# Transformer block with layer norm, sliding-window rotary attention and feed-forward

A Trainium2 kernel in raw Bass for eight cores, and a series of changes to it. Each change is traced through the code, then its result is given.

Each of eight cores handles 2048 tokens of its own and 512 tokens of context, as 20 tiles of 128 rows. Every engine program but GpSimd's, which runs its own load loops, walks the one list `PLAN` and runs only the events it knows, and semaphores order the engines. For a tile, `LS` takes statistics on VectorE, `LC` normalises on ScalarE, `LT` transposes on TensorE into `psS` or `psTO`, and `LD` copies the result into `ln1T`. `P` events project keys, values and queries in quarters into the four banks of `psA` and `psB`, `RA` and `RD` evict and rotate them, and the attention, output projection and feed-forward events follow. The prologue interleaves the first tiles with the first projections, while GpSimd loads weights into `wr` and the sync queue loads rows into `xb`.

## The inputs

The reference program's inputs, by name, type and shape, before any split over the cores:

~~~text
L0_attn_x: float32 [2, 8192, 2048]
L0_attn_Wq: float32 [2048, 2048]
L0_attn_Wk: float32 [2048, 2048]
L0_attn_Wv: float32 [2048, 2048]
L0_attn_Wo: float32 [2048, 2048]
L0_ffn_W0: float32 [8192, 2048]
L0_ffn_bias0: float32 [8192]
L0_ffn_W1: float32 [2048, 8192]
L0_ffn_bias1: float32 [2048]
~~~

## The kernel

This version passes the check below. Parts that the changes do not touch are left out, as marked.

~~~python
import numpy as np
import ml_dtypes
from contextlib import ExitStack
import concourse.bass as bass
import concourse.mybir as mybir
from concourse.bass_utils import run_bass_kernel_spmd
F32 = mybir.dt.float32
BF16 = mybir.dt.bfloat16
U16 = mybir.dt.uint16
AF = mybir.ActivationFunctionType
OP = mybir.AluOpType
BF = ml_dtypes.bfloat16
B, S, D, H, HD, WIN = 2, 8192, 2048, 16, 128, 512
TOWN = 2048
CTX = TOWN + WIN
DFF = 8192
SCALE = float(HD) ** -0.5
NEGM = -1.0e9
EPS = 1e-5
NU = 8
NT1 = CTX // 128
NT2 = TOWN // 128
NPROJ = 28 * NU
NITEM = NPROJ + 4 * NT2
NSTEP = 32 * NU
NGRP = NSTEP // 4
WR1 = 8
WR2 = 5
NKC, NVC, NQC = 6, 6, 4
KB = 1024
def proj_items():
    items = []
    for u in range(NU):
        for b in range(5):
            items += [("K", u, b, 0), ("K", u, b, 1), ("V", u, b, 0), ("V", u, b, 1)]
            if b:
                items += [("Q", u, b, 0), ("Q", u, b, 1)]
    for t in range(NT2):
        items += [("Y", t, fc, 0) for fc in range(4)]
    return items
ITEMS = proj_items()
ITEM_AT = {it: k for k, it in enumerate(ITEMS)}
LAST_OF_BLOCK = {(u, b): max(k for k, it in enumerate(ITEMS[:NPROJ]) if it[1:3] == (u, b))
                 for u in range(NU) for b in range(5)}
ROPES = [k for k, it in enumerate(ITEMS) if it[0] in "KQ"]
ROPE_NO = {k: r for r, k in enumerate(ROPES)}
VS = [k for k, it in enumerate(ITEMS) if it[0] == "V"]
V_NO = {k: r for r, k in enumerate(VS)}
DREL = [k for k, it in enumerate(ITEMS) if it[0] != "V"]
DREL_NO = {k: r for r, k in enumerate(DREL)}
def step_of(i):
    u, r = divmod(i, 32)
    qb, r = divmod(r, 8)
    hh, qc = divmod(r, 4)
    return u, qb, hh, qc
def last_step(u, qb):
    return (u * 4 + qb) * 8 + 7
def step_slot(i):
    u, r = divmod(i, 32)
    if u == 0:
        pos = 23 + r * 23 / 32
    elif u == 1:
        pos = 46 + r * 6 / 8
    else:
        pos = 28 * u + 14 + r * 7 / 8
    return int(4 * pos)
def tiles_of_block(b, turns):
    k0, k1, v0 = (ITEM_AT[(kind, 0, b, x)] for kind, x in (("K", 0), ("K", 1), ("V", 0)))
    ev = []
    for j in range(4):
        ev += [("P", k0, j), ("P", k1, j)] + turns[j]
        ev += [("P", v0 + j // 2, 2 * (j % 2)), ("P", v0 + j // 2, 2 * (j % 2) + 1)]
        if j == 1:
            ev.append(("RA", v0))
    return ev
def prologue():
    def p(k, qs=range(4)):
        return [("P", k, q) for q in qs]
    def turn(t):
        ev = [("LT", t), ("LD", t)]
        if t + 1 < NT1:
            ev.append(("LC", t + 1))
        if t + 2 < NT1:
            ev.append(("LS", t + 2))
        return ev
    ev = [("X", t) for t in range(4)] + [("TB", 0)] + [("X", t) for t in range(4, 8)]
    ev += [("TB", 1), ("X", 8), ("X", 9), ("TB", 2)] + [("X", t) for t in range(10, 14)]
    ev += [("TB", 3)] + [("X", t) for t in range(14, 18)] + [("TB", 4), ("X", 18), ("X", 19),
                                                            ("MSK", 0)]
    ev += [("LS", 0), ("LC", 0), ("LS", 1), ("LT", 0), ("WU", 20, 1), ("LC", 1), ("LD", 0),
           ("LS", 2), ("LT", 1), ("WU", 28, 2), ("LC", 2), ("LD", 1), ("LS", 3), ("LT", 2),
           ("WU", 28, 3), ("LC", 3), ("LD", 2), ("LT", 3), ("LD", 3)]
    ev += p(0) + [("RA", 0)] + p(1) + [("RA", 1), ("RD", 0)]
    ev += p(2, (0, 1)) + p(3, (0, 1)) + [("RD", 1), ("LS", 4)] + p(2, (2, 3)) + [("RA", 2)]
    ev += [("LC", 4), ("LS", 5)] + p(3, (2, 3)) + [("RA", 3), ("WU", 44, 4)] + turn(4)
    ev += tiles_of_block(1, [[("WU", 8, 5)] + turn(5), [("WU", 8, 6)] + turn(6)[:-1],
                             [("WU", 8, 7), ("LT", 7), ("LD", 7), ("LS", 8)], []])
    ev += [("RA", 4), ("RD", 4), ("RA", 5), ("RD", 5), ("LC", 8), ("LS", 9), ("RA", 7)]
    ev += p(8) + turn(8) + [("RA", 8)] + p(9) + [("RD", 8), ("RA", 9), ("RD", 9)]
    ev += tiles_of_block(2, [turn(9), turn(10), turn(11), turn(12)])
    ev += [("RA", 10), ("RD", 10), ("RA", 11), ("RD", 11), ("RA", 13)]
    ev += p(14) + [("RA", 14)] + p(15, (0,)) + turn(13) + p(15, (1, 2, 3))
    ev += [("RD", 14), ("RA", 15), ("RD", 15)]
    ev += tiles_of_block(3, [turn(14), turn(15), turn(16), turn(17)])
    ev += [("RA", 16), ("RD", 16), ("RA", 17), ("RD", 17), ("RA", 19)]
    ev += p(20, (0, 1)) + turn(18) + p(20, (2, 3)) + [("RA", 20)] + p(21, (0,)) + turn(19)
    ev += p(21, (1, 2, 3))
    return ev
def plan():
    at = {}
    for i in range(NSTEP):
        h = step_slot(i)
        assert h not in at
        at[h] = i
    for d in range(4):
        at[step_slot(NSTEP - 1) + 4 * (d + 1)] = NSTEP + d
    ev = prologue()
    blocks = {4 * LAST_OF_BLOCK[(u, b)] + 4: 5 * u + b for u in range(NU) for b in range(5)}
    turn = {}
    outs = {}
    lnr = {4 * (NPROJ + 4 * t + 4) + 1: t for t in range(NT2 - 1)}
    lnp = {4 * (NPROJ + 4 * t + 4) + 2 * j + 2: (t, j) for t in range(NT2 - 1) for j in range(4)}
    lt2 = []
    for h in range(88, 4 * NITEM):
# ... lines 125 to 141 left out
        if i is not None:
            if 2 <= i <= NSTEP + 1:
                ev.append(("N", i - 2))
            if 3 <= i <= NSTEP + 2:
                turn[h + 1] = i - 3
            if i >= 7 and (i - 7) % 4 == 0:
                outs[h + 1] = (i - 7) // 4
        if h in blocks and blocks[h] + 2 < 5 * NU:
            ev.append(("TB", blocks[h] + 2))
        ev.append(("P", k, q))
        if h in turn:
            ev.append(("T", turn[h]))
        if h in outs:
            ev.append(("O", outs[h]))
# ... lines 156 to 159 left out
        if ITEMS[k][0] == "Y" and q == 3:
# ... lines 161 to 163 left out
            if w % 4 == 2 and w >= 6:
                lt2.append(("T2", (w - 6) // 4, 1))
        if lt2 and h not in turn and h - 1 not in turn:
            ev.append(lt2.pop(0))
    ev += lt2
# ... lines 169 to 176 left out
PLAN = plan()
T_USE = {}
P_DONE = {}
for _e in PLAN:
    if _e[0] in ("T", "T2"):
        T_USE[_e] = len(T_USE)
    if _e[0] == "P" and _e[2] == 3:
        P_DONE[_e[1]] = len(P_DONE) + 1
def evicted(k):
    if ITEMS[k][0] == "V":
        return "sVev", V_NO[k] + 1
    return "sDrel", DREL_NO[k] + 1
def f2_order():
    order = [(t, n) for t in range(8) for n in range(8)]
    order += [(t, n) for n in range(8, 56) for t in range(8)]
    order += [(t, n) for t in range(8) for n in range(56, 64)]
    return order
F2_ORDER = f2_order()
def f2_piece_end(fc_no, q):
    if q >= 14:
        return "sF2", 8 * fc_no + 8
    return "sW1", 13 * fc_no + max(q, 1)
def ring2(j):
    half, r = divmod(j, 128)
    if r < 64:
        return half, "w0", r, 0
    return half, "w1", (r - 64) // 16, (r - 64) % 16
def ring2_end(j):
    half, kind, a, q = ring2(j)
    if kind == "w0":
        return "sF1", 64 * half + a + 1
    return f2_piece_end(4 * half + a, q)
def build_nc():
    nc = bass.Bass("TRN2", target_bir_lowering=False, dynamic_dma_scratch_size=16384)
    def dram_in(name, shape, dtype=F32):
        return nc.dram_tensor(name, shape, dtype, kind="ExternalInput").ap()
# ... lines 213 to 221 left out
    hal_in = dram_in("hal", [128, 1])
    idm_in = dram_in("idm", [128, 128], BF16)
    o_sp = nc.dram_tensor("o_sp", [4, 128, 8192], BF16, kind="Internal").ap()
    y_sp = nc.dram_tensor("y_sp", [TOWN, D], F32, kind="Internal").ap()
    l2_sp = nc.dram_tensor("l2_sp", [2, 128, 8, 2048], BF16, kind="Internal").ap()
    out = nc.dram_tensor("out", [TOWN, D], F32, kind="ExternalOutput").ap()
    base = (nc.sbuf_base + 63) // 64 * 64
    def sb(name, cols, dtype, kb):
        return nc.alloc_sbuf_tensor_at(name, [128, cols], dtype, offset=base + int(kb * KB))
# ... lines 231 to 254 left out
    l2T = sb("l2T", 8 * 2048, BF16, 140)
    g = [sb(f"g{n}", 1024, BF16, 2 * n if n < 56 else 188 + 2 * (n - 56)) for n in range(64)]
    b1t = sb("b1t", D, F32, 132)
    yb = [sb(f"yb{j}", 512, F32, 172 + 2 * j) for j in range(8)]
    idm = sb("idm_s", 128, BF16, 204)
    bias0 = sb("bias0_s", 64, F32, 204.25)
    eps_t = sb("eps_t", 1, F32, 204.5)
# ... lines 262 to 271 left out
    with ctx:
        e = ctx.enter_context
        psA = e(nc.psum_tensor("psA", [128, 1024], F32))
        psB = e(nc.psum_tensor("psB", [128, 1024], F32))
        psS = e(nc.psum_tensor("psS", [128, 1024], F32))
        psTO = e(nc.psum_tensor("psTO", [128, 1024], F32))
        wide = [psA, psB, psS, psTO]
        psS16 = psS.bitcast(BF16)
        psT16 = psTO.bitcast(BF16)
        def bank(n):
            return wide[n // 2][:, (n % 2) * 512:(n % 2) * 512 + 512]
        names = (["sIdm", "sEps", "sB0", "sMsk", "sHal", "sHm", "sSt", "sAl", "sLn", "sLT", "sLda", "sLdb",
                  "sP", "sVev", "sDrel", "sE2", "sRp", "sKQ", "sS", "sMka", "sTtr", "sE", "sRec",
                  "sNrm", "sT", "sTc", "sTri", "sO", "sOe", "sYa", "sYs", "sLp", "sF1", "sGel",
                  "sF2", "sW1", "sFe", "sB1", "sBd", "sL2ld"]
                 + [f"sX{j}" for j in range(4)] + [f"sTab{j}" for j in range(2)]
                 + [f"sWr{j}" for j in range(WR1)] + [f"sWf{j}" for j in range(WR2)]
                 + [f"sWo{j}" for j in range(4)] + [f"sOst{j}" for j in range(2)]
                 + [f"sOT{j}" for j in range(2)] + [f"sXy{j}" for j in range(3)]
                 + [f"sYst{j}" for j in range(3)] + [f"sL2s{j}" for j in range(2)]
                 + [f"sYb{j}" for j in range(8)] + [f"sOut{j}" for j in range(8)])
        sem = {n: e(nc.semaphore(n)) for n in names}
        def chunk_end(u, b):
            return last_step(u, min(b, 3))
        with nc.Block() as blk:
            @blk.gpsimd
            def _(p):
                for j in range(6 * NU):
                    u, r = divmod(j, 6)
                    if j == 0:
                        p.wait_ge(sem["sX2"], 16)
                    if j == 4:
                        p.wait_ge(sem["sX2"], 32)
                    if j in (6, 7):
                        p.wait_ge(sem["sSt"], 12 + j)
                    if j >= WR1:
                        uo, ro = divmod(j - WR1, 6)
                        kind = ("K", "K", "V", "V", "Q", "Q")[ro]
                        which = (0, 1, 1, 1, 0, 1)[ro]
                        p.wait_ge(sem["sP"], ITEM_AT[(kind, uo, 4, which)] + 1)
                    p.dma_start(wr[j % WR1][:], wqkv[j, :, :]).then_inc(sem[f"sWr{j % WR1}"], 16)
                for fc in range(4):
                    p.wait_ge(sem["sP"], LAST_OF_BLOCK[(NU - 1, fc)] + 1)
                    for q in range(4):
                        p.dma_start(wo[fc][:, q * 2048:(q + 1) * 2048],
                                    wo_r[4 * fc + q, :, :]).then_inc(sem[f"sWo{fc}"], 16)
                p.wait_ge(sem["sO"], NGRP)
                for j in range(256):
                    half, kind, a, q = ring2(j)
                    if j < WR2:
                        p.wait_ge(sem["sP"], NPROJ + 24 + 8 * j)
                    else:
                        name, value = ring2_end(j - WR2)
                        p.wait_ge(sem[name], value)
                    src = w0_r[a, :, :] if kind == "w0" else w1_r[16 * a + q, :, :]
                    p.dma_start(wf[j % WR2][:], src).then_inc(sem[f"sWf{j % WR2}"], 16)
            @blk.sync
            def _(s):
                s.dma_start(idm[:], idm_in).then_inc(sem["sIdm"], 16)
                yload = [0]
                def ost_done(grp):
                    for j in range(2):
                        n = (grp - j) // 2 + 1
                        if n > 0:
                            s.wait_ge(sem[f"sOst{j}"], 16 * n)
                def load_yb(ei):
                    half, r = divmod(ei, 32)
                    fc, t = divmod(r, 8)
                    if ei >= 8:
                        s.wait_ge(sem[f"sOut{t}"], 16 * (ei // 8))
                    row = (half * 8 + t) * 128
                    s.dma_start(yb[t][:], y_sp[row:row + 128, fc * 512:(fc + 1) * 512]
                                ).then_inc(sem[f"sYb{t}"], 16)
                for ev in PLAN:
                    if ev[0] == "X":
                        t = ev[1]
                        if t >= 4:
                            s.wait_ge(sem["sLn"], t - 3)
                        if t in (4, 8):
                            s.wait_ge(sem[f"sWr{t // 2}"], 16)
                        s.dma_start(xb[t % 4][:], x_ctx[t * 128:(t + 1) * 128, :]
                                    ).then_inc(sem[f"sX{t % 4}"], 16)
                    elif ev[0] == "TB":
                        n = ev[1]
                        if n >= 2:
                            uo, bo = divmod(n - 2, 5)
                            lastk = max(k for k in ROPES if k <= LAST_OF_BLOCK[(uo, bo)])
                            s.wait_ge(sem["sKQ"], ROPE_NO[lastk] + 1)
                        s.dma_start(tab[n % 2][:], tab_in[n % 5, :, :]
                                    ).then_inc(sem[f"sTab{n % 2}"], 16)
                    elif ev[0] == "MSK":
                        s.wait_ge(sem["sLn"], NT1 - 1)
                        s.dma_start(msk[:], msk_in).then_inc(sem["sMsk"], 16)
                        s.dma_start(hal[:], hal_in).then_inc(sem["sHal"], 16)
                        s.dma_start(bias0[:], bias0_t).then_inc(sem["sB0"], 16)
                    elif ev[0] == "O":
                        gi = ev[1]
                        u, qb, hh, _q = step_of(4 * gi)
# ... lines 370 to 377 left out
                    elif ev[0] == "P" and ev[2] == 0:
                        k = ev[1]
                        w = k - NPROJ
                        if w == -4:
                            s.wait_ge(sem["sP"], LAST_OF_BLOCK[(NU - 2, 4)] + 1)
                            s.dma_start(yt[0][:], x_ctx[WIN:WIN + 128, :]
                                        ).then_inc(sem["sXy0"], 16)
                        if w == -2:
                            s.wait_ge(sem["sP"], ITEM_AT[("K", NU - 1, 4, 1)] + 1)
                            s.dma_start(yt[1][:], x_ctx[WIN + 128:WIN + 256, :]
                                        ).then_inc(sem["sXy1"], 16)
                        if w == 1:
                            s.wait_ge(sem["sP"], NPROJ)
                            s.dma_start(yt[2][:], x_ctx[WIN + 256:WIN + 384, :]
                                        ).then_inc(sem["sXy2"], 16)
# ... lines 393 to 395 left out
                        if w == 18:
                            ost_done(4 * (8 * (NU - 1)) // 4 + 5)
                            s.wait_ge(sem["sP"], NPROJ + 16)
                            s.dma_start(oT[0][:], o_sp[2, :, :]).then_inc(sem["sOT0"], 16)
                        if w == 34:
                            ost_done(NGRP - 1)
                            s.wait_ge(sem["sP"], NPROJ + 32)
                            s.dma_start(oT[1][:], o_sp[3, :, :]).then_inc(sem["sOT1"], 16)
                        if w == 46:
# ... lines 405 to 438 left out
                            s.wait_ge(sem["sF1"], 64)
                            s.dma_start(l2T[:].rearrange("p (t f) -> p t f", t=8), l2_sp[1, :, :, :]
                                        ).then_inc(sem["sL2ld"], 16)
                        for t in range(8):
                            ei = 32 * half + 8 * fc + t
                            row = (half * 8 + t) * 128
                            s.wait_ge(sem["sFe"], ei + 1)
                            s.dma_start(out[row:row + 128, fc * 512:(fc + 1) * 512],
                                        yb[t][:]).then_inc(sem[f"sOut{t}"], 16)
                        if 4 * half + fc < 7:
                            for t in range(8):
                                load_yb(32 * half + 8 * fc + 8 + t)
                for t in range(8):
                    s.wait_ge(sem[f"sOut{t}"], 16 * 8)
            @blk.tensor
            def _(tn):
                tn.wait_ge(sem["sIdm"], 16)
                for ev in PLAN:
                    if ev[0] == "WU":
                        t = ev[2]
                        if t >= 2:
                            tn.wait_ge(sem["sLda"], t - 1)
                        for _j in range(ev[1]):
                            tn.matmul((psS, psTO)[t % 2][:, 0:128], idm[:], idm[:],
                                      start=True, stop=True)
                    elif ev[0] == "LT":
                        t = ev[1]
                        tn.wait_ge(sem["sLn"], t + 1)
                        if t >= 2:
                            tn.wait_ge(sem["sLda"], t - 1)
                        if t >= 10:
                            tn.wait_ge(sem["sLdb"], t - 9)
                        pt = (psS16, psT16)[t % 2]
                        for ic in range(16):
                            ins = tn.transpose(pt[:, ic * 128:(ic + 1) * 128],
                                               lnb[t % 2][:, ic * 128:(ic + 1) * 128], idm[:])
                        ins.then_inc(sem["sLT"], 1)
                    elif ev[0] == "P":
                        k, q = ev[1:]
                        kind, u, b, x = ITEMS[k]
                        pb = bank(k % 4)
                        by_tile = u == 0 and 1 <= b <= 3 and kind in "KV"
                        if by_tile and kind == "K" and x == 0:
                            t = 4 * b + q
                            tn.wait_ge(sem["sLda"], t + 1)
                            if t >= 8:
                                tn.wait_ge(sem["sLdb"], t - 7)
                        if kind == "V" and u == 0 and b == 0 and q == 2 and x == 0:
                            tn.wait_ge(sem["sWr3"], 16)
                        if q == 0:
                            if k >= 4:
                                name, value = evicted(k - 4)
                                tn.wait_ge(sem[name], value)
                            if kind in "KVQ":
                                if u == 0 and kind == "K" and x == 0 and not by_tile:
                                    tn.wait_ge(sem["sLda"], 4 * (b + 1))
                                    if b:
                                        tn.wait_ge(sem["sLdb"], 4 * b - 4)
                                if (kind == "K" and b == 0) or (kind == "Q" and b == 1):
                                    j = 6 * u + x + (4 if kind == "Q" else 0)
                                    tn.wait_ge(sem[f"sWr{j % WR1}"], 16 * (j // WR1 + 1))
                                if kind == "V" and b == 0 and x == 0:
                                    for j in (6 * u + 2, 6 * u + 3)[:2 if u else 1]:
                                        tn.wait_ge(sem[f"sWr{j % WR1}"], 16 * (j // WR1 + 1))
                            else:
                                if u == 0:
                                    tn.wait_ge(sem[f"sWo{b}"], 64)
# ... lines 506 to 514 left out
                        elif kind in "KQ":
                            w = wr[(6 * u + x + (4 if kind == "Q" else 0)) % WR1]
                            for i in range(4 * q, 4 * q + 4):
                                ins = tn.matmul(pb, w[:, i * 128:(i + 1) * 128],
                                                ln1T[b][:, i * 512:(i + 1) * 512],
                                                start=(i == 0), stop=(i == 15))
                        elif kind == "V":
                            half, i0 = (q % 2, q // 2 * 8) if u == b == 0 else (q // 2, q % 2 * 8)
                            tt = 2 * x + half
                            pv = pb[:, half * 256:half * 256 + 256]
                            w = wr[(6 * u + 2 + i0 // 8) % WR1]
                            for i in range(i0, i0 + 8):
                                ins = tn.matmul(pv, ln1T[b][:, i * 512 + tt * 128:
# ... lines 528 to 530 left out
                                                stop=(i == 15 and (half == 1 or u + b > 0)))
                        else:
                            ob = oT[(u // 4) % 2]
                            for h in range(4 * q, 4 * q + 4):
# ... lines 535 to 538 left out
                        if q == 3:
                            ins.then_inc(sem["sP"], 1)
                    elif ev[0] == "S":
                        i = ev[1]
# ... lines 543 to 546 left out
                        if i:
                            tn.wait_ge(sem["sTtr"], i)
                        else:
                            tn.wait_ge(sem["sLda"], NT1)
                            tn.wait_ge(sem["sLdb"], NT1 - 8)
                        qt = qc_[(4 * u + qb) % NQC][:, hh * 512 + qc * 128:hh * 512 + (qc + 1) * 128]
                        k0 = kc[(5 * u + qb) % NKC]
# ... lines 554 to 556 left out
                        for lo, hi in zip(cuts[:-1], cuts[1:]):
                            kt, c0 = (k0, hh * 512 + qc * 128) if lo < n0 else (k1, hh * 512 - n0)
                            ins = tn.matmul(psS[:, lo:hi], qt, kt[:, c0 + lo:c0 + hi],
                                            start=True, stop=True)
                        ins.then_inc(sem["sS"], 1)
                    elif ev[0] == "T":
# ... lines 563 to 567 left out
                        for j in range(4):
                            ins = tn.transpose(psT16[:, j * 128:(j + 1) * 128],
                                               pex[i % 4][:, j * 128:(j + 1) * 128], idm[:])
                        ins.then_inc(sem["sT"], 1)
                    elif ev[0] == "O":
# ... lines 573 to 602 left out
                    elif ev[0] == "F1":
# ... lines 604 to 613 left out
                        elif half == 1 and n < 2:
                            tn.wait_ge(sem["sFe"], 24 + 2 * n + 2)
                        else:
                            tn.wait_ge(sem["sGel"], 64 * half + n - 1)
                        lv = l2T[:].rearrange("p (t i c) -> p t i c", t=8, i=16)
# ... lines 619 to 625 left out
                    elif ev[0] == "F2":
# ... lines 627 to 630 left out
                        for t, n in F2_ORDER:
# ... lines 632 to 644 left out
                            if fc == 0:
                                if t == 0 and 0 < n < 56:
                                    tn.wait_ge(sem["sGel"], 64 * half + n + 1)
                                elif t == 0:
                                    tn.wait_ge(sem["sGel"], 64 * half + n + 1)
                            bk = (t + 4) % 8 if half == 0 else t
                            ins = tn.matmul(bank(bk), g[n][:, t * 128:(t + 1) * 128],
                                            wf[j % WR2][:, (n % 4) * 512:(n % 4 + 1) * 512],
# ... lines 653 to 658 left out
            def _(sc):
# ... lines 660 to 662 left out
                def rstd_chain(t, done):
# ... lines 664 to 675 left out
                    al[0] += 1
                def normalise(t, dst, src):
                    j = t % 4
                    return sc.activation(dst, src, AF.Identity, scale=rstd[:, j:j + 1],
                                         bias=nmr[:, j:j + 1])
                for ev in PLAN:
                    if ev[0] == "LC":
                        t = ev[1]
                        rstd_chain(t, ("sSt", t + 1))
                        sc.wait_ge(sem["sAl"], al[0])
                        if t >= 2:
                            sc.wait_ge(sem["sLT"], t - 1)
                        normalise(t, lnb[t % 2][:], xb[t % 4][:]).then_inc(sem["sLn"], 1)
                    elif ev[0] == "LD":
                        t = ev[1]
                        if t < 8:
                            continue
                        sc.wait_ge(sem["sLT"], t + 1)
                        dst = ln1T[t // 4][:].rearrange("p (i s) -> p i s", i=16)[
                            :, 8:16, (t % 4) * 128:(t % 4 + 1) * 128]
                        pt = (psS16, psT16)[t % 2]
                        sc.copy(dst, pt[:, 1024:2048].rearrange("p (i s) -> p i s", i=8)
                                ).then_inc(sem["sLdb"], 1)
                    elif ev[0] == "RA":
                        k = ev[1]
                        kind, u, b, x = ITEMS[k]
                        pb = bank(k % 4)
                        if kind == "Y":
                            continue
                        sc.wait_ge(sem["sP"], P_DONE[k])
                        if kind in "KQ":
                            r = ROPE_NO[k]
                            if r >= 2:
                                sc.wait_ge(sem["sRp"], r - 1)
                            pr = wide[(k % 4) // 2]
                            c0 = (k % 2) * 512
                            sc.copy(e2[r % 2][0:64, :], pr[64:128, c0:c0 + 512])
                            sc.copy(e2[r % 2][64:128, :], pr[0:64, c0:c0 + 512]
                                    ).then_inc(sem["sE2"], 1)
                        else:
                            c = 5 * u + b
                            if c >= NVC:
                                uo, bo = divmod(c - NVC, 5)
                                sc.wait_ge(sem["sO"], chunk_end(uo, bo) // 4 + 1)
                            sc.copy(vc[c % NVC][:, x * 512:(x + 1) * 512], pb
                                    ).then_inc(sem["sVev"], 1)
                    elif ev[0] == "E":
                        i = ev[1]
# ... lines 724 to 730 left out
                    elif ev[0] == "T":
# ... lines 732 to 735 left out
                        sc.wait_ge(sem["sT"], T_USE[ev] + 1)
                        sc.copy(pT[gi % 2][:, qc * 640:qc * 640 + 512], psT16[:, 0:512]
                                ).then_inc(sem["sTc"], 1)
                    elif ev[0] == "O":
                        gi = ev[1]
                        sc.wait_ge(sem["sO"], gi + 1)
                        if gi >= 2:
                            sc.wait_ge(sem[f"sOst{gi % 2}"], 16 * (gi // 2))
                        sc.copy(ost[gi % 2][:], psTO[:, 512:1024]).then_inc(sem["sOe"], 1)
                    elif ev[0] == "LR":
                        t = ev[1]
# ... lines 747 to 768 left out
            def _(v):
                v.memset(eps_t[:], EPS).then_inc(sem["sEps"], 1)
                nst = [0]
                for ev in PLAN:
                    if ev[0] == "LS":
                        t = ev[1]
                        j = t % 4
                        v.wait_ge(sem[f"sX{j}"], 16 * (t // 4 + 1))
                        so = (t % 2) * 24
                        for q in range(4):
                            ins = v.bn_stats(stats[:, so + 6 * q:so + 6 * q + 6],
                                             xb[j][:, q * 512:(q + 1) * 512])
                        ins.then_inc(sem["sRec"], 1)
                        nst[0] += 1
                        v.wait_ge(sem["sRec"], nst[0])
                        v.bn_aggr(aggr[:, 2 * j:2 * j + 2], stats[:, so:so + 24]
                                  ).then_inc(sem["sRec"], 1)
                        nst[0] += 1
                        v.wait_ge(sem["sRec"], nst[0])
                        v.tensor_scalar(nmean[:, j:j + 1], aggr[:, 2 * j:2 * j + 1], -1.0, None,
                                        OP.mult).then_inc(sem["sSt"], 1)
                    elif ev[0] == "LD":
                        t = ev[1]
                        ni = 16 if t < 8 else 8
                        v.wait_ge(sem["sLT"], t + 1)
                        dst = ln1T[t // 4][:].rearrange("p (i s) -> p i s", i=16)[
                            :, 0:ni, (t % 4) * 128:(t % 4 + 1) * 128]
                        pt = (psS16, psT16)[t % 2]
                        v.tensor_copy(dst, pt[:, 0:ni * 128].rearrange("p (i s) -> p i s", i=ni)
                                      ).then_inc(sem["sLda"], 1)
                    elif ev[0] == "RD":
                        k = ev[1]
                        kind, u, b, x = ITEMS[k]
                        pb = bank(k % 4)
                        if kind in "KQ":
                            r = ROPE_NO[k]
                            n = 5 * u + b
                            v.wait_ge(sem[f"sTab{n % 2}"], 16 * (n // 2 + 1))
                            v.wait_ge(sem["sE2"], r + 1)
                            v.tensor_tensor(tt1[r % 2][:], pb, tab[n % 2][:, 0:512], OP.mult
                                            ).then_inc(sem["sDrel"], 1)
                            v.tensor_tensor(tt2[r % 2][:], e2[r % 2][:], tab[n % 2][:, 512:1024],
                                            OP.mult).then_inc(sem["sRp"], 1)
                            if kind == "K":
                                if n >= NKC:
                                    uo, bo = divmod(n - NKC, 5)
                                    v.wait_ge(sem["sS"], chunk_end(uo, bo) + 1)
                                dst = kc[n % NKC]
                            else:
                                cq = 4 * u + b - 1
                                if cq >= NQC:
                                    uo, bo = divmod(cq - NQC, 4)
                                    v.wait_ge(sem["sS"], last_step(uo, bo) + 1)
                                dst = qc_[cq % NQC]
                            v.wait_ge(sem["sRp"], r + 1)
                            v.tensor_tensor(dst[:, x * 512:(x + 1) * 512], tt1[r % 2][:],
                                            tt2[r % 2][:], OP.add).then_inc(sem["sKQ"], 1)
                        elif kind == "Y":
                            t, fc = u, b
                            j = t % 3
                            if fc == 0:
                                v.wait_ge(sem[f"sXy{j}"], 16 * (t // 3 + 1))
                            v.wait_ge(sem["sP"], k + 1)
                            yc = yt[j][:, fc * 512:(fc + 1) * 512]
                            v.tensor_tensor(yc, pb, yc, OP.add).then_inc(sem["sDrel"], 1)
# ... lines 834 to 848 left out
                    elif ev[0] == "S":
# ... lines 850 to 858 left out
                        if qb == 0:
                            sh = psS[:, 0:512 - qc * 128]
                            v.tensor_scalar(sh, sh, hal[:, 0:1], None, OP.add
                                            ).then_inc(sem["sHm"], 1)
                            v.wait_ge(sem["sHm"], 8 * u + 4 * hh + qc + 1)
                        v.copy_predicated(psS[:, 0:128], msk[:, 0:128].bitcast(U16),
                                          psS[:, 512:640]).then_inc(sem["sMka"], 1)
                        v.wait_ge(sem["sMka"], i + 1)
                        v.tensor_scalar(sneg[i % 2][:], psS[:, 0:512], -SCALE, 3.0e38,
                                        OP.mult, OP.min, accum_out=mneg[:, i % 8:i % 8 + 1]
                                        ).then_inc(sem["sTtr"], 1)
                    elif ev[0] == "M":
                        gi = ev[1]
                        v.wait_ge(sem["sTc"], T_USE[("T", 4 * gi + 3)] + 1)
                        pt = pT[gi % 2][:, 0:2560].rearrange("p (q c) -> p q c", q=4)
                        lo = msk[:, 128:256].unsqueeze(1).broadcast_to([128, 4, 128])
                        hi = msk[:, 256:384].unsqueeze(1).broadcast_to([128, 4, 128])
                        v.tensor_tensor(pt[:, :, 512:640], pt[:, :, 0:128], hi, OP.mult)
                        v.tensor_tensor(pt[:, :, 0:128], pt[:, :, 0:128], lo, OP.mult
                                        ).then_inc(sem["sTri"], 1)
                    elif ev[0] == "N":
# ... lines 880 to 923 left out
    def by_head(w):
        return w.T[:, perm].reshape(16, 128, H, HD).transpose(2, 1, 0, 3).reshape(NU, 2, 128, 2048)
# ... lines 926 to 963 left out
def kernel(**inputs):
    in_maps = _host_prep(inputs)
    nc = build_nc()
    res = run_bass_kernel_spmd(nc, in_maps, core_ids=list(range(8)))
    x = np.asarray(inputs["L0_attn_x"])
    full = np.empty((B, S, D), dtype=np.float32)
    for c in range(8):
        b, q = c // 4, c % 4
        full[b, q * TOWN:(q + 1) * TOWN, :] = res.results[c]["out"]
    return full
~~~

## The check

Each version is built for the chip and then run in the instruction-level simulator with its race detector on. The run must end, and the outputs must be finite and agree with the reference within bounds. A version can fail by a data race (a PSUM bank conflict among them), a semaphore race, a deadlock, NaN or inf, wrong values, a read of memory that it has not written, or a refusal by the build. The simulator fills memory that was never written with NaN and refuses most reads of bytes that still belong to an earlier tile.

## Change 1, to the kernel above

~~~diff
--- before.py
+++ after.py
@@ -93,8 +93,8 @@
     ev += p(0) + [("RA", 0)] + p(1) + [("RA", 1), ("RD", 0)]
     ev += p(2, (0, 1)) + p(3, (0, 1)) + [("RD", 1), ("LS", 4)] + p(2, (2, 3)) + [("RA", 2)]
     ev += [("LC", 4), ("LS", 5)] + p(3, (2, 3)) + [("RA", 3), ("WU", 44, 4)] + turn(4)
-    ev += tiles_of_block(1, [[("WU", 8, 5)] + turn(5), [("WU", 8, 6)] + turn(6)[:-1],
-                             [("WU", 8, 7), ("LT", 7), ("LD", 7), ("LS", 8)], []])
+    ev += tiles_of_block(1, [[("WU", 8, 5)] + turn(5), [("WU", 8, 6)] + turn(6),
+                             [("WU", 8, 7), ("LT", 7), ("LD", 7)], []])
     ev += [("RA", 4), ("RD", 4), ("RA", 5), ("RD", 5), ("LC", 8), ("LS", 9), ("RA", 7)]
     ev += p(8) + turn(8) + [("RA", 8)] + p(9) + [("RD", 8), ("RA", 9), ("RD", 9)]
     ev += tiles_of_block(2, [turn(9), turn(10), turn(11), turn(12)])
~~~

The change moves `("LS", 8)` in the block 1 prologue from after `("LD", 7)` to the end of `turn(6)`, ahead of `("LT", 7)` and `("LD", 7)`. Two things are to be checked: whether the load of `xb[0]` that this event waits for on `sX0` can finish without `("LD", 7)`, and whether the `stats`, `aggr` and `nmean` columns it rewrites have no reader left.

`("LS", 8)` has j = 0 and waits for 16 * (8 // 4 + 1) = 48 on `sX0`, which the loads of tiles 0, 4 and 8 supply. The load of tile 8 waits for 5 on `sLn` and for 16 on `sWr4`. The fifth `sLn` comes from `("LC", 4)`, which needs `("LS", 4)` and `("LT", 2)`. `sWr4` comes from the load j == 4, which needs tile 6 in `xb[2]`, and that load waits for 3 on `sLn`. All of these events stand ahead of `("LT", 7)`, so no wait leads from this load back to `("LD", 7)`.

`("LS", 8)` rewrites `stats` columns 0:24. Their last reader is the `bn_aggr` of tile 6, after which VectorE waited on `sRec`. The `aggr` and `nmean` columns of j = 0 last served tile 4. `("LC", 4)` waits on `sAl` after its `rstd_chain`, and only then does `normalise` raise `sLn` to 5. That count releases the load of tile 8, whose arrival `("LS", 8)` waits for, so every reader has finished.

Verdict: it passes the check.

Result: the version passed the check.

## Change 2, to the kernel above

~~~diff
--- before.py
+++ after.py
@@ -694,15 +694,16 @@
                         dst = ln1T[t // 4][:].rearrange("p (i s) -> p i s", i=16)[
                             :, 8:16, (t % 4) * 128:(t % 4 + 1) * 128]
                         pt = (psS16, psT16)[t % 2]
-                        sc.copy(dst, pt[:, 1024:2048].rearrange("p (i s) -> p i s", i=8)
-                                ).then_inc(sem["sLdb"], 1)
+                        if t >= 2:
+                            sc.copy(dst, pt[:, 1024:2048].rearrange("p (i s) -> p i s", i=8)
+                                    ).then_inc(sem["sLdb"], 1)
                     elif ev[0] == "RA":
                         k = ev[1]
                         kind, u, b, x = ITEMS[k]
                         pb = bank(k % 4)
                         if kind == "Y":
                             continue
-                        sc.wait_ge(sem["sP"], P_DONE[k])
+                        sc.wait_ge(sem["sP"], k + 1)
                         if kind in "KQ":
                             r = ROPE_NO[k]
                             if r >= 2:
@@ -789,7 +790,7 @@
                                         OP.mult).then_inc(sem["sSt"], 1)
                     elif ev[0] == "LD":
                         t = ev[1]
-                        ni = 16 if t < 8 else 8
+                        ni = 16 if t < 2 else 8
                         v.wait_ge(sem["sLT"], t + 1)
                         dst = ln1T[t // 4][:].rearrange("p (i s) -> p i s", i=16)[
                             :, 0:ni, (t % 4) * 128:(t % 4 + 1) * 128]
~~~

The change narrows the vector copy in `LD` to eight pieces from tile 2 on, puts the scalar copy under `t >= 2`, and makes `RA` wait for `k + 1` on `sP`. Two things are to be checked: whether all sixteen pieces of `ln1T` are written for every tile, and whether `sP` can reach `k + 1` without later scalar events when `tiles_of_block` places `("RA", v0)`.

In the scalar `LD` branch, `if t < 8:` with its `continue` still stands ahead of the new `if t >= 2:`, so ScalarE copies pieces 8:16 only for tiles 8 to 19. VectorE now writes sixteen pieces for tiles 0 and 1 and eight for all others. Pieces 8 to 15 of tiles 2 to 7 have no writer. Item 0 waits for 4 on `sLda`, which the shortened copies still supply. Its third quarter reads `ln1T[b][:, i * 512:(i + 1) * 512]` with b = 0 and i = 8, where columns 256:512, those of tiles 2 and 3, were never written.

The `sP` count holds a second fault. `("RA", 6)` waits for 7, and the latest ScalarE event that items 4 and 5 need is `("LC", 7)`, which stands earlier. `("RA", 12)` waits for 13, but items 0 to 9 and 12 make 11. Item 10's last quarter waits for 4 on `sLdb`, whose fourth increment is `("LD", 11)`, behind `("RA", 12)` on ScalarE. That circle lies in block 2. Item 0 runs long before it and reads the unwritten part of `ln1T[0]` first.

Verdict: it reads memory that it has not written, or goes out of bounds.

Result: the version read memory that it had not written, or went out of bounds.

~~~text
RuntimeError: Attempt to read data for sbuf tensor ln1T0_43 (id: 6) accessed memory that's partially uninitialized
~~~

## Change 3, on top of change 1

~~~diff
--- before.py
+++ after.py
@@ -298,12 +298,8 @@
             def _(p):
                 for j in range(6 * NU):
                     u, r = divmod(j, 6)
-                    if j == 0:
-                        p.wait_ge(sem["sX2"], 16)
-                    if j == 4:
-                        p.wait_ge(sem["sX2"], 32)
-                    if j in (6, 7):
-                        p.wait_ge(sem["sSt"], 12 + j)
+                    if 1 <= j <= 7:
+                        p.wait_ge(sem["sSt"], (2, 3, 3, 5, 6, 14, 14)[j - 1])
                     if j >= WR1:
                         uo, ro = divmod(j - WR1, 6)
                         kind = ("K", "K", "V", "V", "Q", "Q")[ro]
@@ -347,8 +343,6 @@
                         t = ev[1]
                         if t >= 4:
                             s.wait_ge(sem["sLn"], t - 3)
-                        if t in (4, 8):
-                            s.wait_ge(sem[f"sWr{t // 2}"], 16)
                         s.dma_start(xb[t % 4][:], x_ctx[t * 128:(t + 1) * 128, :]
                                     ).then_inc(sem[f"sX{t % 4}"], 16)
                     elif ev[0] == "TB":
~~~

The change paces the first `wr` loads by counts of `sSt` instead of `sX2`, and drops the waits on `sWr2` and `sWr4` before two `xb` loads. Two things are to be checked: whether each `sSt` count is reached by `LS` events that do not depend on the load it holds back, and whether every `wr` and `xb` load still follows the last use of its bytes.

`("LS", t)` raises `sSt` to t + 1. Loads j = 1, 2 and 3 wait for 2, 3 and 3, from `("LS", 1)` and `("LS", 2)`, which precede every projection. Loads 4 and 5 wait for 5 and 6. `("LS", 4)` follows `("RD", 1)`, which needs items 0 and 1 and so only `wr[0]` and `wr[1]`; `("LS", 5)` adds only tile 5 in `xb[1]`. Loads 6 and 7 wait for 14, from `("LS", 13)` in block 2. Events up to there read `wr[0]` to `wr[5]`, while `wr[6]` and `wr[7]` are first read by items 28 and 29. No count depends on a load that it holds back.

Loads 0 to 7 fill the eight `wr` slots once each, and reuse still waits under `if j >= WR1`. The old 18 and 19 released nothing either: what `LS` uses, `xb`, `stats` and `aggr`, serves on to tile 19. Each `xb` load from tile 4 on keeps `s.wait_ge(sem["sLn"], t - 3)`, so tile t - 4 is normalised, and `LC` had waited for its statistics. `sWr2` and `sWr4` guarded no reader of `xb`; TensorE still waits on both.

Verdict: it passes the check.

Result: the version passed the check.

## Change 4, on top of change 3

~~~diff
--- before.py
+++ after.py
@@ -93,8 +93,8 @@
     ev += p(0) + [("RA", 0)] + p(1) + [("RA", 1), ("RD", 0)]
     ev += p(2, (0, 1)) + p(3, (0, 1)) + [("RD", 1), ("LS", 4)] + p(2, (2, 3)) + [("RA", 2)]
     ev += [("LC", 4), ("LS", 5)] + p(3, (2, 3)) + [("RA", 3), ("WU", 44, 4)] + turn(4)
-    ev += tiles_of_block(1, [[("WU", 8, 5)] + turn(5), [("WU", 8, 6)] + turn(6),
-                             [("WU", 8, 7), ("LT", 7), ("LD", 7)], []])
+    ev += tiles_of_block(1, [[("WU", 8, 5)] + turn(5), [("WU", 8, 6)] + turn(6)[:-1],
+                             [("WU", 8, 7), ("LT", 7), ("LD", 7), ("LS", 8)], []])
     ev += [("RA", 4), ("RD", 4), ("RA", 5), ("RD", 5), ("LC", 8), ("LS", 9), ("RA", 7)]
     ev += p(8) + turn(8) + [("RA", 8)] + p(9) + [("RD", 8), ("RA", 9), ("RD", 9)]
     ev += tiles_of_block(2, [turn(9), turn(10), turn(11), turn(12)])
~~~

The change moves `("LS", 8)` in the block 1 prologue from the end of `turn(6)` to after `("LD", 7)`. Two things are to be checked: whether no event up to `("LD", 7)` depends, directly or through a `wr` load, on the `sSt` count that this event supplies, and whether `("LS", 8)` still appears once, in tile order and ahead of `("LC", 8)`.

`("LS", 8)` raises `sSt` from 8 to 9. Among the events up to `("LD", 7)`, the `LC` events wait for at most 8, in `("LC", 7)`. `("LD", 7)` waits for 8 on `sLT`, and `("LT", 7)` for 8 on `sLn` and 6 on `sLda`, all from tiles up to 7. On GpSimd, loads j = 1 to 5 wait for at most 6, which `("LS", 5)` supplies. Loads 6 and 7 wait for 14, but `wr[6]` and `wr[7]` are first read by items 28 and 29. Nothing ahead of `("LS", 8)` waits for the ninth count.

`turn(6)` is `LT`, `LD`, `("LC", 7)`, `("LS", 8)`, and `[:-1]` drops its last entry, so the event in the third turn's list is the only one. `("LS", 7)` stands in `turn(5)`, and the line after the block gives `("LC", 8), ("LS", 9)`. Count 9 therefore means tile 8. Its `aggr` columns are free, because 48 on `sX0` needs the load that waited for 5 on `sLn`, after `("LC", 4)`. Tile 12 cannot replace `xb[0]` before `sLn` is 9, from `("LC", 8)`.

Verdict: it passes the check.

Result: the version passed the check.

## Change 5, on top of change 1

~~~diff
--- before.py
+++ after.py
@@ -454,14 +454,7 @@
             def _(tn):
                 tn.wait_ge(sem["sIdm"], 16)
                 for ev in PLAN:
-                    if ev[0] == "WU":
-                        t = ev[2]
-                        if t >= 2:
-                            tn.wait_ge(sem["sLda"], t - 1)
-                        for _j in range(ev[1]):
-                            tn.matmul((psS, psTO)[t % 2][:, 0:128], idm[:], idm[:],
-                                      start=True, stop=True)
-                    elif ev[0] == "LT":
+                    if ev[0] == "LT":
                         t = ev[1]
                         tn.wait_ge(sem["sLn"], t + 1)
                         if t >= 2:
~~~

The change removes the `WU` branch from the tensor program, so its matmuls of `idm` into `psS` and `psTO` and its waits on `sLda` are no longer issued. Two things are to be checked: whether each remaining tensor event holds by itself every `sLda` wait it needs, and whether no later read or accumulation in `psS` or `psTO` relies on what those matmuls left.

A `WU` event waited for t - 1 on `sLda` from t = 2 on and raised no semaphore. The next tensor event after each one is `("LT", t)` with the same t, and that branch holds its own `tn.wait_ge(sem["sLda"], t - 1)`. Item 0 waits for 4 on `sLda`, and the quarters of item 4 wait for 5, 6, 7 and 8. Items 5, 6 and 7 read each tile of block 1 only behind the matching quarter of item 4. Every remaining event thus carries the waits it needs.

The removed matmuls wrote `(psS, psTO)[t % 2][:, 0:128]`. `("LT", t)` then writes 16 * 128 = 2048 bf16 columns, 4096 bytes, which is all of the same tensor, before `LD` reads it. The Trainium skill's page "PSUM — Partial Sum Buffer" says that a transpose of 2-byte elements never accumulates: it overwrites and clears the bank's written bits. Neither data nor bits of those matmuls outlived the transposes. The projections use `bank(k % 4)`, which lies in `psA` and `psB`, and the score matmuls in `psS` carry `start=True`.

Verdict: it passes the check.

Result: the version passed the check.
